# A change to a kernel

A Trainium2 kernel in Tile for eight cores. Each change is traced through the code before it is run; then its result is given, and at the end why.

## The inputs

From the reference program:

~~~python
kernel_name = 'mk_decoder_preln_d1_seqx_r4_38d478'
~~~

The reference program's inputs, by name, type and shape, before any split over the cores:

~~~text
x: bfloat16 [4, 512, 512]
ctx_1024: bfloat16 [4, 512, 256]
L0_attn_W_DKV_w: bfloat16 [128, 512]
L0_attn_W_DKV_b: bfloat16 [128]
L0_attn_W_UK_w: bfloat16 [2048, 128]
L0_attn_W_UK_b: bfloat16 [2048]
L0_attn_W_UV_w: bfloat16 [2048, 128]
L0_attn_W_UV_b: bfloat16 [2048]
L0_attn_W_KR_w: bfloat16 [64, 128]
L0_attn_W_KR_b: bfloat16 [64]
L0_attn_W_DQ_w: bfloat16 [384, 512]
L0_attn_W_DQ_b: bfloat16 [384]
L0_attn_W_UQ_w: bfloat16 [2048, 384]
L0_attn_W_UQ_b: bfloat16 [2048]
L0_attn_W_QR_w: bfloat16 [64, 128]
L0_attn_W_QR_b: bfloat16 [64]
L0_attn_W_O_w: bfloat16 [512, 2048]
L0_attn_W_O_b: bfloat16 [512]
L0_xattn_Wq: bfloat16 [128, 256]
L0_xattn_bq: bfloat16 [128]
L0_xattn_Wk: bfloat16 [128, 256]
L0_xattn_bk: bfloat16 [128]
L0_ffn_router_w: bfloat16 [8, 512]
L0_ffn_wg: bfloat16 [8, 512, 352]
L0_ffn_wu: bfloat16 [8, 512, 352]
L0_ffn_wd: bfloat16 [8, 352, 512]
L0_ffn_sg: bfloat16 [512, 704]
L0_ffn_su: bfloat16 [512, 704]
L0_ffn_sd: bfloat16 [704, 512]
~~~

## The kernel

This version passes the check below. Lines that stand in the diff are not repeated here, as marked.

~~~python
import concourse.bass as bass
import concourse.tile as tile
from concourse import mybir
F32 = mybir.dt.float32
BF = mybir.dt.bfloat16
F16 = mybir.dt.float16
F32R = mybir.dt.float32r
ALU = mybir.AluOpType
ACT = mybir.ActivationFunctionType
AX = mybir.AxisListType
ALL8 = ("core_a", "core_b", "hbm")
BATCH = ("core_a", "core_b")
NH = 16
E, H = 8, 352
HS = 704
def input_shard_spec():
    return {
        "x": (BATCH, None, None),
        "ctx_1024": (BATCH, None, None),
        "L0_attn_W_UV_w": (ALL8, None),
        "L0_attn_W_UV_b": (ALL8,),
        "L0_attn_W_O_w": (None, ALL8),
    }
def kernel(tc, ins, outs):
    nc = tc.nc
    out = outs[0]
    I = {k.replace("L0_attn_", "").replace("L0_xattn_", "x").replace("L0_ffn_", "f"): v for k, v in ins.items()}
    from contextlib import ExitStack
    with ExitStack() as es:
        es.enter_context(nc.allow_non_contiguous_dma(reason="small bias columns"))
        sb = es.enter_context(tc.sbuf_pool(name="sb", bufs=1))
        wk = es.enter_context(tc.sbuf_pool(name="wk", bufs=2))
        ps = es.enter_context(tc.psum_pool(name="ps", bufs=2))
        off_pe = nc.tensor.snap((nc.tensor.partition_id() % 2) * 256)
        half_pl = nc.gpsimd.snap(nc.gpsimd.partition_id() % 2)
        wuq = sb.tile([128, NH, 384], BF, name="wuq", tag="wq")
        wuk = sb.tile([128, NH, 128], BF, name="wuk", tag="wuk")
        wuv = sb.tile([128, 2, 128], BF, name="wuv")
        wo = sb.tile([128, 4, 256], BF, name="wo")
        bq = sb.tile([128, NH], BF, name="bq")
        bv = sb.tile([128, 2], BF, name="bv")
        xraw = sb.tile([128, 4, 512], BF, name="xraw", tag="r4a")
# ... lines 43 to 84 stand in the diff
        nc.sync.dma_start(out=sg[:], in_=I["fsg"][:, :].rearrange("(c p) h -> p c h", p=128))
        nc.sync.dma_start(out=su[:], in_=I["fsu"][:, :].rearrange("(c p) h -> p c h", p=128))
# ... lines 87 to 101 stand in the diff
                                pattern=[[-1, 128]], channel_multiplier=1)
        idb = sb.tile([128, 128], BF, name="idb")
        nc.vector.tensor_copy(idb[:], idf[:])
        idh = sb.tile([128, 128], F16, name="idh")
        nc.vector.tensor_copy(idh[:], idf[:])
        ones = sb.tile([128, 128], F16, name="ones")
        nc.gpsimd.memset(ones[:], 1.0)
        nhalf = sb.tile([128, 4], F32, name="nhalf")
        nc.gpsimd.memset(nhalf[:], -0.5)
        def p_s():
            return ps.tile([128, 2, 512], F32, name="p_s", tag="s", bufs=2)
        def p_a():
            return ps.tile([128, 512], F32, name="p_a", tag="a", bufs=2)
        def p_t(dt):
            return ps.tile([128, 1024], dt, name="p_t", tag="t", bufs=2)
        mm = nc.tensor.matmul
        G8 = [list(range(8))]
        def ln_stats(srcs, name):
            nt = len(srcs)
            mv = sb.tile([128, nt, 2], F32, name=name + "_mv")
            ve = sb.tile([128, nt], F32, name=name + "_ve")
            rs = sb.tile([128, nt], F32, name=name + "_rs")
            for t, src in enumerate(srcs):
                st = wk.tile([128, 6], F32, name="bnst", bufs=4)
                nc.vector.bn_stats(out=st[:], in_=src)
                nc.vector.bn_aggr(out=mv[:, t, :], in_=st[:])
# ... lines 128 to 318 stand in the diff
                if 0 <= i - 3 < NH:
# ... lines 320 to 325 stand in the diff
                    st_norm(i - 1)
                if 0 <= i - 3 < NH:
# ... lines 328 to 387 stand in the diff
            for c in range(4):
                mm(p[:, 0:8], lhsT=x2T[:, c, t * 128:(t + 1) * 128], rhs=rwT[:, c, :], start=(c == 0), stop=(c == 3))
            nm = wk.tile([128, 1], F32, name="nm")
            nc.vector.tensor_reduce(out=nm[:], in_=p[:, 0:8], axis=AX.X, op=ALU.max, negate=True)
            ex = wk.tile([128, 8], F32, name="ex")
            sm = wk.tile([128, 1], F32, name="sm")
            nc.scalar.activation(ex[:], p[:, 0:8], ACT.Exp, bias=nm[:], accum_out=sm[:])
            rsm = wk.tile([128, 1], F32, name="rsm")
            nc.vector.reciprocal(rsm[:], sm[:])
            gs = wk.tile([128, 8], F32, name="gs")
            nc.vector.tensor_scalar_mul(gs[:], ex[:], rsm[:])
            top = wk.tile([128, 8], F32, name="top")
            nc.vector.max(out=top[:], in_=gs[:])
            mk = wk.tile([128, 8], F32, name="mk")
            dm = wk.tile([128, 1], F32, name="dm")
            nc.vector.scalar_tensor_tensor(out=mk[:], in0=gs[:], scalar=top[:, 1:2], in1=gs[:], op0=ALU.is_ge, op1=ALU.mult, accum_out=dm[:])
            dm2 = wk.tile([128, 1], F32, name="dm2")
            nc.vector.tensor_scalar_add(dm2[:], dm[:], 1e-20)
            rdm = wk.tile([128, 1], F32, name="rdm")
            nc.vector.reciprocal(rdm[:], dm2[:])
            nc.vector.tensor_scalar_mul(gate[:, t, :], mk[:], rdm[:])
        def ffn_half(wgt, wut, nh, tag):
            chunks = [(o, min(128, nh - o)) for o in range(0, nh, 128)]
            act = wk.tile([128, len(chunks), 256], BF, name="act", tag="act", bufs=2)
            for j, (o, n) in enumerate(chunks):
                p = p_a()
                for i, w in enumerate((wgt, wut)):
                    for c in range(4):
                        mm(p[0:n, i * 256:(i + 1) * 256], lhsT=w[:, c, o:o + n], rhs=x2T[:, c, :], start=(c == 0), stop=(c == 3))
                sl = wk.tile([128, 256], BF, name="sl", bufs=3)
                nc.scalar.activation(sl[0:n, :], p[0:n, 0:256], ACT.Silu)
                nc.vector.tensor_tensor(out=act[0:n, j, :], in0=p[0:n, 256:512], in1=sl[0:n, :], op=ALU.mult)
            return act, chunks
        acc = x2
        a, chunks = ffn_half(sg, su, HS, "sh")
        p = p_s()
        for t in range(2):
            for j, (o, n) in enumerate(chunks):
                mm(p[:, t, :], lhsT=a[0:n, j, t * 128:(t + 1) * 128], rhs=sd[0:n, j, :], start=(j == 0), stop=(j == len(chunks) - 1))
            nc.vector.tensor_tensor(out=acc[:, t, :], in0=p[:, t, :], in1=acc[:, t, :], op=ALU.add)
        res = sb.tile([128, 2, 512], BF, name="res", tag="r4a")
        for e in range(E):
            wge, wue, wde = ew(e)
            a, chunks = ffn_half(wge, wue, H, "ex")
            p = p_s()
            for t in range(2):
                for j, (o, n) in enumerate(chunks):
                    mm(p[:, t, :], lhsT=a[0:n, j, t * 128:(t + 1) * 128], rhs=wde[0:n, j, :], start=(j == 0), stop=(j == len(chunks) - 1))
                dst = res if e == E - 1 else acc
                nc.vector.scalar_tensor_tensor(out=dst[:, t, :], in0=p[:, t, :], scalar=gate[:, t, e:e + 1], in1=acc[:, t, :], op0=ALU.mult, op1=ALU.add)
        every = sb.tile([128, 8, 1024], BF, name="every", tag="allB")
        with tc.collective(replica_groups=G8, shared_outs=[every[:]], sems=1) as cc:
            (s,) = cc.sems
            cc.remote_dma_broadcast_einops(every[:], res[:].rearrange("p t d -> p (t d)"), remote_sem=s, repeat="R p f -> S p R f")
            cc.wait_inc(s, 16, acquire=[every[:]])
        nc.sync.dma_start(out=out[:, :, :].rearrange("b (h t p) d -> p (b h) t d", h=2, t=2),
                          in_=every[:].rearrange("p r (t d) -> p r t d", t=2))
~~~

## The check

Each version is built for the chip and then run in the instruction-level simulator with its race detector on. The run must end, and the outputs must be finite and agree with the reference within bounds. A version can fail by a data race, a semaphore race, a deadlock, NaN or inf, wrong values, a read of memory that it has not written, or a refusal by the build. The simulator fills memory that was never written with NaN and refuses most reads of bytes that still belong to an earlier tile. Tile gives a tile its slot at its first write; tiles of one tag take their slots in the order in which the code first writes them, while other ready work may be reordered; a deadlock over slots is found when the kernel is built. The race detector takes semaphore waits and drains, with what follows from them, as order. Queue order serves between TensorE's matmuls and transposes, except in the row-tile case below; on another engine it does not order a compute instruction's write after an earlier compute instruction's read, whatever the distance. It also counts as data races, when nothing orders them, two engines on one PSUM bank and 32-partition quadrant, reads included; two matmuls from different row tiles of one tiling mode into one bank and quadrant; and two Pool instructions in which different Q7 cores both read or both write the same 16 partitions, the cores being counted from each operand's start partition. A wait on an engine's compute instruction covers its earlier compute instructions. Most reads of SBUF or PSUM bytes last written under another tensor's name are refused, padding included.

## Change 1, to the kernel above

~~~diff
--- before.py
+++ after.py
@@ -43,42 +43,39 @@
         ctx = sb.tile([128, 4, 256], BF, name="ctx", tag="ctx")
         wdkv = sb.tile([128, 512], BF, name="wdkv")
         wdq = sb.tile([128, 3, 512], BF, name="wdq", tag="wdq")
-        bdkv = sb.tile([128, 1], BF, name="bdkv")
-        bdq = sb.tile([128, 3], BF, name="bdq")
+        xbb = sb.tile([128, 2], BF, name="xbb")
         bo = sb.tile([128, 512], BF, name="bo")
         xwq = sb.tile([128, 256], BF, name="xwq")
         xwk = sb.tile([128, 256], BF, name="xwk")
-        xbq = sb.tile([128, 1], BF, name="xbq")
-        xbk = sb.tile([128, 1], BF, name="xbk")
         rw = sb.tile([8, 512], BF, name="rw")
         def pcol(v):
             return v[:].rearrange("(c p) -> p c", p=128)
         UQ = I["W_UQ_w"][:, :].rearrange("(h p) c -> p h c", p=128)
         UK = I["W_UK_w"][:, :].rearrange("(h p) c -> p h c", p=128)
         X = I["x"][0, :, :].rearrange("(t p) d -> p t d", p=128)
+        bcol = sb.tile([128, 8], F32, name="bcol")
         nc.sync.dma_start(out=xraw[:, 0:2], in_=X[:, 0:2])
         nc.scalar.dma_start(out=xraw[:, 2:4], in_=X[:, 2:4])
+        nc.gpsimd.dma_start(out=bcol[:, 0:1], in_=pcol(I["W_DKV_b"]))
+        nc.gpsimd.dma_start(out=bcol[:, 1:4], in_=pcol(I["W_DQ_b"]))
         nc.sync.dma_start(out=wdkv[:], in_=I["W_DKV_w"][:, :])
         nc.scalar.dma_start(out=wdq[:], in_=I["W_DQ_w"][:, :].rearrange("(c p) d -> p c d", p=128))
         nc.sync.dma_start(out=wuk[:], in_=UK)
-        nc.scalar.dma_start(out=wuq[:, 0:4], in_=UQ[:, 0:4])
+        nc.scalar.dma_start(out=bq[:], in_=pcol(I["W_UQ_b"]))
+        nc.sync.dma_start(out=wuq[:, 0:4], in_=UQ[:, 0:4])
+        nc.sync.dma_start(out=wo[:], in_=I["W_O_w"][:, :].rearrange("(c p) d -> p c d", p=128))
+        nc.sync.dma_start(out=wuv[:], in_=I["W_UV_w"][:, :].rearrange("(h p) c -> p h c", p=128))
+        nc.sync.dma_start(out=bv[:], in_=pcol(I["W_UV_b"]))
         nc.sync.dma_start(out=wuq[:, 4:8], in_=UQ[:, 4:8])
-        nc.sync.dma_start(out=bdkv[:], in_=pcol(I["W_DKV_b"]))
-        nc.sync.dma_start(out=bdq[:], in_=pcol(I["W_DQ_b"]))
-        nc.sync.dma_start(out=bq[:], in_=pcol(I["W_UQ_b"]))
         nc.sync.dma_start(out=wuq[:, 8:12], in_=UQ[:, 8:12])
         nc.sync.dma_start(out=wuq[:, 12:16], in_=UQ[:, 12:16])
+        nc.sync.dma_start(out=bo[:], in_=I["W_O_b"][:].partition_broadcast(128))
         nc.sync.dma_start(out=ctx[:], in_=I["ctx_1024"][0, :, :].rearrange("(t p) d -> p t d", p=128))
         nc.sync.dma_start(out=xwq[:], in_=I["xWq"][:, :])
         nc.sync.dma_start(out=xwk[:], in_=I["xWk"][:, :])
-        nc.sync.dma_start(out=xbq[:], in_=pcol(I["xbq"]))
-        nc.sync.dma_start(out=xbk[:], in_=pcol(I["xbk"]))
-        nc.sync.dma_start(out=wo[:], in_=I["W_O_w"][:, :].rearrange("(c p) d -> p c d", p=128))
-        nc.sync.dma_start(out=wuv[:], in_=I["W_UV_w"][:, :].rearrange("(h p) c -> p h c", p=128))
-        nc.sync.dma_start(out=bv[:], in_=pcol(I["W_UV_b"]))
-        nc.sync.dma_start(out=bo[:], in_=I["W_O_b"][:].partition_broadcast(128))
+        nc.sync.dma_start(out=xbb[:, 0:1], in_=pcol(I["xbq"]))
+        nc.sync.dma_start(out=xbb[:, 1:2], in_=pcol(I["xbk"]))
         nc.sync.dma_start(out=rw[:], in_=I["frouter_w"][:, :])
-        EA = 5
         sg = sb.tile([128, 4, HS], BF, name="sg")
         su = sb.tile([128, 4, HS], BF, name="su")
         sd = sb.tile([128, 6, 512], BF, name="sd")
@@ -87,15 +84,16 @@
         nc.sync.dma_start(out=sd[:, 0:5, :], in_=I["fsd"][0:640, :].rearrange("(c p) d -> p c d", p=128))
         nc.sync.dma_start(out=sd[0:64, 5, :], in_=I["fsd"][640:704, :])
         EW = 2 * 4 * H + 3 * 512
-        def load_experts(w, e0, n):
-            for i in range(n):
-                e = e0 + i
-                nc.sync.dma_start(out=w[:, i, 0:4 * H].rearrange("p (c h) -> p c h", c=4), in_=I["fwg"][e].rearrange("(c p) h -> p c h", p=128))
-                nc.sync.dma_start(out=w[:, i, 4 * H:8 * H].rearrange("p (c h) -> p c h", c=4), in_=I["fwu"][e].rearrange("(c p) h -> p c h", p=128))
-                nc.sync.dma_start(out=w[:, i, 8 * H:8 * H + 1024].rearrange("p (c d) -> p c d", c=2), in_=I["fwd"][e, 0:256, :].rearrange("(c p) d -> p c d", p=128))
-                nc.sync.dma_start(out=w[0:96, i, 8 * H + 1024:], in_=I["fwd"][e, 256:352, :])
-        weA = sb.tile([128, EA, EW], BF, name="weA")
-        load_experts(weA, 0, EA)
+        we = {}
+        def load_expert(e, tag):
+            w = sb.tile([128, EW], BF, name=f"we{e}", tag=tag)
+            nc.sync.dma_start(out=w[:, 0:4 * H].rearrange("p (c h) -> p c h", c=4), in_=I["fwg"][e].rearrange("(c p) h -> p c h", p=128))
+            nc.sync.dma_start(out=w[:, 4 * H:8 * H].rearrange("p (c h) -> p c h", c=4), in_=I["fwu"][e].rearrange("(c p) h -> p c h", p=128))
+            nc.sync.dma_start(out=w[:, 8 * H:8 * H + 1024].rearrange("p (c d) -> p c d", c=2), in_=I["fwd"][e, 0:256, :].rearrange("(c p) d -> p c d", p=128))
+            nc.sync.dma_start(out=w[0:96, 8 * H + 1024:], in_=I["fwd"][e, 256:352, :])
+            we[e] = w
+        for e in range(E - 1):
+            load_expert(e, f"we{e}")
         idf = sb.tile([128, 128], F32, name="idf")
         nc.gpsimd.memset(idf[:], 0.0)
         nc.gpsimd.affine_select(out=idf[:], in_=idf[:], compare_op=ALU.not_equal, fill=1.0, base=0,
@@ -128,191 +126,259 @@
             nc.vector.tensor_scalar_add(ve[:], mv[:, :, 1], 1e-5)
             nc.gpsimd.tensor_tensor(out=rs[:], in0=ve[:], in1=nhalf[:, 0:nt], op=ALU.pow)
             return mv, rs
+        ET = mybir.EngineType
+        tiles = {}
         wdkvT = sb.tile([128, 4, 128], F32R, name="wdkvT", tag="wdkvT")
-        pt = p_t(BF)
-        for c in range(4):
-            nc.tensor.transpose(pt[:, c * 128:(c + 1) * 128], wdkv[:, c * 128:(c + 1) * 128], idb[:])
-        nc.scalar.copy(wdkvT[:].rearrange("p c k -> p (c k)"), pt[:, 0:512])
         wdqT = sb.tile([128, 4, 384], F32R, name="wdqT", tag="wdqT")
-        for cc2 in range(2):
+        xT = sb.tile([128, 4, 512], F32R, name="xT", tag="xT")
+        cqT = sb.tile([128, 3, 256], F32R, name="cqT")
+        ckvT = sb.tile([128, 512], F32R, name="ckvT")
+        ckv = sb.tile([128, 4, 128], F16, name="ckv")
+        qbs = sb.tile([128, NH], F32, name="qbs")
+        scale = 1.0 / (128.0 ** 0.5)
+        def st_wdkvT():
+            pt = p_t(BF)
+            for c in range(4):
+                nc.tensor.transpose(pt[:, c * 128:(c + 1) * 128], wdkv[:, c * 128:(c + 1) * 128], idb[:])
+            nc.scalar.copy(wdkvT[:].rearrange("p c k -> p (c k)"), pt[:, 0:512])
+        def st_wdqT(g):
             pt = p_t(BF)
             for k in range(2):
                 for j in range(3):
-                    c = cc2 * 2 + k
+                    c = g * 2 + k
                     nc.tensor.transpose(pt[:, (k * 3 + j) * 128:(k * 3 + j + 1) * 128], wdq[:, j, c * 128:(c + 1) * 128], idb[:])
-            nc.scalar.copy(wdqT[:, cc2 * 2:cc2 * 2 + 2, :].rearrange("p c k -> p (c k)"), pt[:, 0:768])
-        xT = sb.tile([128, 4, 512], F32R, name="xT", tag="xT")
-        for g in range(2):
-            mv, rs = ln_stats([xraw[:, 2 * g + k, :] for k in range(2)], f"l1{g}")
-            mrs = sb.tile([128, 2], F32, name=f"l1_mrs{g}")
-            nc.vector.scalar_tensor_tensor(out=mrs[:], in0=mv[:, :, 0], scalar=-1.0, in1=rs[:], op0=ALU.mult, op1=ALU.mult)
-            for k in range(2):
-                t = 2 * g + k
-                xn = sb.tile([128, 512], F32, name=f"l1_n{t}", tag=f"xn{t}")
-                if k == 0:
-                    nc.vector.tensor_scalar(out=xn[:], in0=xraw[:, t, :], scalar1=mv[:, k, 0:1], scalar2=rs[:, k:k + 1],
-                                            op0=ALU.subtract, op1=ALU.mult)
-                else:
-                    nc.scalar.activation(xn[:], xraw[:, t, :], ACT.Identity, bias=mrs[:, k:k + 1], scale=rs[:, k:k + 1])
-                p = p_a()
-                for c in range(4):
-                    nc.tensor.transpose(p[:, c * 128:(c + 1) * 128], xn[:, c * 128:(c + 1) * 128], idf[:])
-                dst, srcp = xT[:, :, t * 128:(t + 1) * 128], p[:].rearrange("p (c q) -> p c q", c=4)
-                if k == 0:
-                    nc.vector.tensor_copy(dst, srcp)
-                else:
-                    nc.scalar.copy(dst, srcp)
-        bcol = sb.tile([128, 8], F32, name="bcol")
-        nc.gpsimd.tensor_copy(bcol[:, 0:1], bdkv[:])
-        nc.gpsimd.tensor_copy(bcol[:, 1:4], bdq[:])
-        nc.gpsimd.tensor_copy(bcol[:, 4:5], xbq[:])
-        nc.gpsimd.tensor_copy(bcol[:, 5:6], xbk[:])
-        cqT = sb.tile([128, 3, 256], F32R, name="cqT")
-        for j in range(3):
+            nc.scalar.copy(wdqT[:, g * 2:g * 2 + 2, :].rearrange("p c k -> p (c k)"), pt[:, 0:768])
+        def st_xn(t, mv, rs, mrs):
+            xn = sb.tile([128, 512], F32, name=f"l1_n{t}", tag=f"xn{t}")
+            if t % 2 == 0:
+                nc.vector.tensor_scalar(out=xn[:], in0=xraw[:, t, :], scalar1=mv[:, t, 0:1], scalar2=rs[:, t:t + 1],
+                                        op0=ALU.subtract, op1=ALU.mult)
+            else:
+                nc.scalar.activation(xn[:], xraw[:, t, :], ACT.Identity, bias=mrs[:, t:t + 1], scale=rs[:, t:t + 1])
+            return xn
+        def st_xT(t, xn):
+            p = ps.tile([128, 512], F32, name="p_x", tag=("a" if t % 2 == 0 else "s"), bufs=2)
+            for c in range(4):
+                nc.tensor.transpose(p[:, c * 128:(c + 1) * 128], xn[:, c * 128:(c + 1) * 128], idf[:])
+            dst, srcp = xT[:, :, t * 128:(t + 1) * 128], p[:].rearrange("p (c q) -> p c q", c=4)
+            if t % 2 == 0:
+                nc.vector.tensor_copy(dst, srcp)
+            else:
+                nc.scalar.copy(dst, srcp)
+        def st_cq(j):
             p = p_a()
             for c in range(4):
                 mm(p[:, 0:256], lhsT=wdqT[:, c, j * 128:(j + 1) * 128], rhs=xT[:, c, bass.ds(off_pe, 256)], start=(c == 0), stop=(c == 3))
             nc.scalar.activation(cqT[:, j, :], p[:, 0:256], ACT.Identity, bias=bcol[:, 1 + j:2 + j])
-        ckvT = sb.tile([128, 512], F32R, name="ckvT")
-        p = p_a()
-        for c in range(4):
-            mm(p[:], lhsT=wdkvT[:, c, :], rhs=xT[:, c, :], start=(c == 0), stop=(c == 3))
-        nc.scalar.activation(ckvT[:], p[:], ACT.Identity, bias=bcol[:, 0:1])
-        ckv = sb.tile([128, 4, 128], F16, name="ckv")
-        p = p_a()
-        for t in range(4):
-            nc.tensor.transpose(p[:, t * 128:(t + 1) * 128], ckvT[:, t * 128:(t + 1) * 128].bitcast(F32), idf[:])
-        nc.vector.tensor_copy(ckv[:].rearrange("p t k -> p (t k)"), p[:])
-        A = sb.tile([128, NH, 384], F32R, name="A", tag="bigA")
-        scale = 1.0 / (128.0 ** 0.5)
-        qbs = sb.tile([128, NH], F32, name="qbs")
-        p = p_a()
-        for h in range(NH):
-            mm(p[:, h:h + 1], lhsT=wuk[:, h, :], rhs=bq[:, h:h + 1], start=True, stop=True)
-        nc.vector.tensor_scalar_mul(qbs[:], p[:, 0:NH], scale)
-        for h in range(NH):
+        def st_ckv():
+            p = ps.tile([128, 512], F32, name="p_x", tag="s", bufs=2)
+            for c in range(4):
+                mm(p[:], lhsT=wdkvT[:, c, :], rhs=xT[:, c, :], start=(c == 0), stop=(c == 3))
+            nc.vector.tensor_scalar_add(ckvT[:], p[:], bcol[:, 0:1])
+        def st_ckvn():
+            p = ps.tile([128, 512], F32, name="p_x", tag="s", bufs=2)
+            for t in range(4):
+                nc.tensor.transpose(p[:, t * 128:(t + 1) * 128], ckvT[:, t * 128:(t + 1) * 128].bitcast(F32), idf[:])
+            nc.scalar.copy(ckv[:].rearrange("p t k -> p (t k)"), p[:])
+        def st_qb():
+            p = p_a()
+            for h in range(NH):
+                mm(p[:, h:h + 1], lhsT=wuk[:, h, :], rhs=bq[:, h:h + 1], start=True, stop=True)
+            nc.vector.tensor_scalar_mul(qbs[:], p[:, 0:NH], scale)
+        def st_a(h):
             p = p_a()
             for c in range(3):
                 mm(p[:, c * 128:(c + 1) * 128], lhsT=wuq[:, h, c * 128:(c + 1) * 128], rhs=wuk[:, h, :], start=True, stop=True)
+            A = wk.tile([128, 384], F32R, name="A", bufs=4)
             if h % 2 == 0:
-                nc.vector.tensor_copy(A[:, h, :], p[:, 0:384])
+                nc.vector.tensor_copy(A[:], p[:, 0:384])
             else:
-                nc.scalar.copy(A[:, h, :], p[:, 0:384])
+                nc.scalar.copy(A[:], p[:, 0:384])
+            tiles["A", h] = A
         ctxT = sb.tile([128, 2, 512], BF, name="ctxT", tag="ctxT")
-        pt = p_t(BF)
-        for c in range(2):
-            for t in range(4):
-                nc.tensor.transpose(pt[:, c * 512 + t * 128:c * 512 + (t + 1) * 128], ctx[:, t, c * 128:(c + 1) * 128], idb[:])
-        nc.scalar.copy(ctxT[:].rearrange("p c t -> p (c t)"), pt[:])
         xwT = sb.tile([128, 4, 128], BF, name="xwT")
-        pt = p_t(BF)
-        for i, w in enumerate((xwq, xwk)):
+        xqk = sb.tile([128, 2, 512], F32R, name="xqk")
+        attT = sb.tile([128, 4, 512], F16, name="attT")
+        def st_ctxT():
+            nc.vector.tensor_copy(bcol[:, 4:6], xbb[:])
+            pt = p_t(BF)
             for c in range(2):
-                nc.tensor.transpose(pt[:, (i * 2 + c) * 128:(i * 2 + c + 1) * 128], w[:, c * 128:(c + 1) * 128], idb[:])
-        nc.scalar.copy(xwT[:].rearrange("p c t -> p (c t)"), pt[:, 0:512])
-        xqk = sb.tile([128, 2, 512], F32R, name="xqk")
-        for i in range(2):
+                for t in range(4):
+                    nc.tensor.transpose(pt[:, c * 512 + t * 128:c * 512 + (t + 1) * 128], ctx[:, t, c * 128:(c + 1) * 128], idb[:])
+            nc.vector.tensor_copy(ctxT[:].rearrange("p c t -> p (c t)"), pt[:])
+            pt = p_t(BF)
+            for i, w in enumerate((xwq, xwk)):
+                for c in range(2):
+                    nc.tensor.transpose(pt[:, (i * 2 + c) * 128:(i * 2 + c + 1) * 128], w[:, c * 128:(c + 1) * 128], idb[:])
+            nc.scalar.copy(xwT[:].rearrange("p c t -> p (c t)"), pt[:, 0:512])
+        def st_xqk(i):
             p = p_a()
             for c in range(2):
                 mm(p[:], lhsT=xwT[:, i * 2 + c, :], rhs=ctxT[:, c, :], start=(c == 0), stop=(c == 1))
             nc.scalar.activation(xqk[:, i, :], p[:], ACT.Identity, bias=bcol[:, 4 + i:5 + i])
-        attT = sb.tile([128, 4, 512], F16, name="attT")
-        for g in range(2):
+        def st_xs(g):
             p = p_s()
-            att = wk.tile([128, 2, 512], F16, name="att", tag="P", bufs=5)
             for k in range(2):
                 m = g * 2 + k
                 mm(p[:, k, :], lhsT=xqk[:, 0, m * 128:(m + 1) * 128], rhs=xqk[:, 1, :], start=True, stop=True)
-            nmx = wk.tile([128, 2], F32, name="nmx", bufs=4)
-            nc.vector.tensor_reduce(out=nmx[:], in_=p[:], axis=AX.X, op=ALU.max, negate=True)
-            den = wk.tile([128, 2], F32, name="den", bufs=4)
+            tiles["xs", g] = p
+        def st_xt(g):
+            P, _ = tiles.pop(("P", 100 + g))
             pt = p_t(F16)
-            for k in range(2):
-                nc.scalar.activation(att[:, k, :], p[:, k, :], ACT.Exp, bias=nmx[:, k:k + 1], accum_out=den[:, k:k + 1])
-                rden = wk.tile([128, 1], F32, name="rden", bufs=4)
-                nc.vector.reciprocal(rden[:], den[:, k:k + 1])
-                nc.gpsimd.tensor_scalar(out=att[:, k, :], in0=att[:, k, :], scalar1=rden[:], scalar2=1.0, op0=ALU.mult, op1=ALU.mult)
             for n in range(4):
                 for k in range(2):
-                    nc.tensor.transpose(pt[:, n * 256 + k * 128:n * 256 + (k + 1) * 128], att[:, k, n * 128:(n + 1) * 128], idh[:])
+                    nc.tensor.transpose(pt[:, n * 256 + k * 128:n * 256 + (k + 1) * 128], P[:, k, n * 128:(n + 1) * 128], idh[:])
             nc.vector.tensor_copy(attT[:, :, g * 256:(g + 1) * 256], pt[:].rearrange("p (n q) -> p n q", n=4))
         payB = sb.tile([128, 2 * 512 + 8], F16, name="payB")
         allB = sb.tile([128, 8, 2 * 512 + 8], F16, name="allB", tag="allB")
-        pt = p_t(BF)
-        for h in range(2):
-            for c in range(4):
-                nc.tensor.transpose(pt[:, h * 512 + c * 128:h * 512 + (c + 1) * 128], wo[:, c, h * 128:(h + 1) * 128], idb[:])
-        woT = sb.tile([128, 2, 512], BF, name="woT", tag="ctxT")
-        nc.scalar.copy(woT[:].rearrange("p h o -> p (h o)"), pt[:])
-        for h in range(2):
+        woT = sb.tile([128, 2, 512], BF, name="woT", tag="ctx2")
+        def st_woT():
+            pt = p_t(BF)
+            for h in range(2):
+                for c in range(4):
+                    nc.tensor.transpose(pt[:, h * 512 + c * 128:h * 512 + (c + 1) * 128], wo[:, c, h * 128:(h + 1) * 128], idb[:])
+            nc.vector.tensor_copy(woT[:].rearrange("p h o -> p (h o)"), pt[:])
+        def st_B(h):
             p = p_a()
             mm(p[:], lhsT=wuv[:, h, :], rhs=woT[:, h, :], start=True, stop=True)
-            nc.vector.tensor_copy(payB[:, h * 512:(h + 1) * 512], p[:])
-        p = p_a()
-        for c in range(4):
-            for h in range(2):
-                mm(p[:, c:c + 1], lhsT=woT[:, h, c * 128:(c + 1) * 128], rhs=bv[:, h:h + 1], start=(h == 0), stop=(h == 1))
-        nc.vector.tensor_copy(payB[:, 1024:1028], p[:, 0:4])
-        nc.vector.tensor_tensor(out=payB[:, 1028:1032], in0=p[:, 0:4], in1=payB[:, 1024:1028], op=ALU.subtract)
-        with tc.collective(replica_groups=G8, shared_outs=[allB[:]], sems=1) as cc:
-            (sB,) = cc.sems
-            cc.remote_dma_broadcast_einops(allB[:], payB[:], remote_sem=sB, repeat="R p f -> S p R f")
-            cc.wait_inc(sB, 16, acquire=[allB[:]])
+            if h == 0:
+                nc.scalar.copy(payB[:, h * 512:(h + 1) * 512], p[:])
+            else:
+                nc.vector.tensor_copy(payB[:, h * 512:(h + 1) * 512], p[:])
+        def st_Bb():
+            p = p_a()
+            for c in range(4):
+                for h in range(2):
+                    mm(p[:, c:c + 1], lhsT=woT[:, h, c * 128:(c + 1) * 128], rhs=bv[:, h:h + 1], start=(h == 0), stop=(h == 1))
+            nc.vector.tensor_copy(payB[:, 1024:1028], p[:, 0:4])
+            nc.vector.tensor_tensor(out=payB[:, 1028:1032], in0=p[:, 0:4], in1=payB[:, 1024:1028], op=ALU.subtract)
+        def st_Bsend():
+            with tc.collective(replica_groups=G8, shared_outs=[allB[:]], sems=1) as cc:
+                (sB,) = cc.sems
+                cc.remote_dma_broadcast_einops(allB[:], payB[:], remote_sem=sB, repeat="R p f -> S p R f")
+                cc.wait_inc(sB, 16, acquire=[allB[:]])
+        obd = sb.tile([128, 2, 4, 128], F16, name="obd", tag="ctx")
+        def st_obd():
+            obs = sb.tile([128, 4], F32, name="obs")
+            obp = sb.tile([128, 8, 4], F32, name="obp")
+            nc.gpsimd.tensor_tensor(out=obp[:], in0=allB[:, :, 1024:1028], in1=allB[:, :, 1028:1032], op=ALU.add)
+            nc.vector.tensor_reduce(out=obs[:], in_=obp[:].rearrange("p r c -> p c r"), axis=AX.X, op=ALU.add)
+            obh = sb.tile([128, 4], F16, name="obh")
+            obl = sb.tile([128, 4], F32, name="obl")
+            obhf = sb.tile([128, 4], F32, name="obhf")
+            nc.vector.tensor_copy(obh[:], obs[:])
+            nc.vector.tensor_sub(obl[:], obs[:], obh[:])
+            nc.vector.tensor_copy(obhf[:], obh[:])
+            for c in range(4):
+                nc.gpsimd.tensor_scalar(out=obd[:, 0, c, :], in0=idh[:], scalar1=obhf[:, c:c + 1], scalar2=1.0, op0=ALU.mult, op1=ALU.mult)
+                nc.gpsimd.tensor_scalar(out=obd[:, 1, c, :], in0=idh[:], scalar1=obl[:, c:c + 1], scalar2=1.0, op0=ALU.mult, op1=ALU.mult)
         xbs = []
-        for t in range(2):
+        def st_xb(t):
             xb = sb.tile([128, 512], F32, name=f"xb{t}", tag=f"xn{2 + t}")
             nc.gpsimd.tensor_tensor(out=xb[:], in0=xraw[:, bass.ds(half_pl * 2 + t, 1), :].rearrange("p a d -> p (a d)"), in1=bo[:], op=ALU.add)
             xbs.append(xb)
-        UT = sb.tile([128, NH, 256], F16, name="UT", tag="wq")
-        Sps, Ps, PTs, Tps, qTs = {}, {}, {}, {}, {}
+        UT = sb.tile([128, NH, 256], F16, name="UT", tag="xT")
         def st_q(h):
             p = p_a()
+            A = tiles.pop(("A", h))
             for c in range(3):
-                mm(p[:, 0:256], lhsT=A[:, h, c * 128:(c + 1) * 128], rhs=cqT[:, c, :], start=(c == 0), stop=(c == 2))
+                mm(p[:, 0:256], lhsT=A[:, c * 128:(c + 1) * 128], rhs=cqT[:, c, :], start=(c == 0), stop=(c == 2))
             qT = wk.tile([128, 256], F32R, name="qT", bufs=3)
             nc.scalar.activation(qT[:], p[:, 0:256], ACT.Identity, bias=qbs[:, h:h + 1], scale=scale)
-            qTs[h] = qT
+            tiles["q", h] = qT
         def st_s(h):
             p = p_s()
-            qT = qTs.pop(h)
+            qT = tiles.pop(("q", h))
             for t in range(2):
                 mm(p[:, t, :], lhsT=qT[:, t * 128:(t + 1) * 128], rhs=ckvT[:], start=True, stop=True)
-            Sps[h] = p
+            tiles["xs", h - 100] = p
         def st_soft(h):
-            p = Sps.pop(h)
+            p = tiles.pop(("xs", h - 100))
             nmx = wk.tile([128, 2], F32, name="nmx", bufs=4)
             nc.vector.tensor_reduce(out=nmx[:], in_=p[:], axis=AX.X, op=ALU.max, negate=True)
             P = wk.tile([128, 2, 512], F16, name="P", bufs=5)
             den = wk.tile([128, 2], F32, name="den", bufs=4)
             for t in range(2):
                 nc.scalar.activation(P[:, t, :], p[:, t, :], ACT.Exp, bias=nmx[:, t:t + 1], accum_out=den[:, t:t + 1])
-            Ps[h] = (P, den)
+            tiles["P", h] = (P, den)
         def st_norm(h):
-            P, den = Ps[h]
+            P, den = tiles["P", h]
             rden = wk.tile([128, 2], F32, name="rden", bufs=4)
             nc.vector.reciprocal(rden[:], den[:])
             for t in range(2):
                 nc.gpsimd.tensor_scalar(out=P[:, t, :], in0=P[:, t, :], scalar1=rden[:, t:t + 1], scalar2=1.0, op0=ALU.mult, op1=ALU.mult)
         def st_t(h):
-            P, _ = Ps.pop(h)
+            P, _ = tiles.pop(("P", h))
             pt = p_t(F16)
             for n in range(4):
                 for t in range(2):
                     nc.tensor.transpose(pt[:, n * 256 + t * 128:n * 256 + (t + 1) * 128], P[:, t, n * 128:(n + 1) * 128], idh[:])
-            Tps[h] = pt
+            tiles["T", h] = pt
         def st_ev(h):
             PT = wk.tile([128, 4, 256], F16, name="PT", bufs=3)
-            nc.vector.tensor_copy(PT[:].rearrange("p n q -> p (n q)"), Tps.pop(h)[:])
-            PTs[h] = PT
+            nc.vector.tensor_copy(PT[:].rearrange("p n q -> p (n q)"), tiles.pop(("T", h))[:])
+            tiles["PT", h] = PT
         def st_u(h):
-            PT = PTs.pop(h)
+            PT = tiles.pop(("PT", h))
             p = p_a()
             for n in range(4):
                 mm(p[:, 0:256], lhsT=ckv[:, n, :], rhs=PT[:, n, :], start=(n == 0), stop=(n == 3))
             nc.scalar.copy(UT[:, h, :], p[:, 0:256])
-        ET = mybir.EngineType
+        rwT = sb.tile([128, 4, 8], BF, name="rwT")
+        def st_rwT():
+            pt = p_t(BF)
+            for c in range(4):
+                nc.tensor.transpose(pt[:, c * 8:(c + 1) * 8], rw[:, c * 128:(c + 1) * 128], idb[0:8, 0:8])
+            nc.scalar.copy(rwT[:].rearrange("p c e -> p (c e)"), pt[:, 0:32])
+        x1 = sb.tile([128, 2, 512], F32, name="x1", tag="wdqT")
+        x2 = sb.tile([128, 2, 512], F32, name="x2", tag="wuk")
+        x1T = sb.tile([128, 4, 256], F16, name="x1T", tag="wdq")
+        x2T = sb.tile([128, 4, 256], F16, name="x2T", tag="wdkvT")
+        x2n = [None, None]
+        pO = {}
+        def st_o(t, h0, h1):
+            if h0 == 0:
+                if t == 0:
+                    pO[0] = p_s()
+                for k in range(2):
+                    mm(pO[0][:, t, :], lhsT=ones[:], rhs=obd[:, k].rearrange("p c q -> p (c q)"), start=(k == 0), stop=False)
+            for h in range(h0, h1):
+                r, hl = h // 2, h % 2
+                mm(pO[0][:, t, :], lhsT=UT[:, h, t * 128:(t + 1) * 128], rhs=allB[:, r, hl * 512:(hl + 1) * 512], start=False, stop=(h == NH - 1))
+            if h1 == NH:
+                nc.vector.tensor_tensor(out=x1[:, t, :], in0=pO[0][:, t, :], in1=xbs[t][:], op=ALU.add)
+        def ln_transpose(src, t, xnT, tag):
+            mv, rs = ln_stats([src], f"{tag}_{t}")
+            xn = sb.tile([128, 512], F16, name=f"{tag}_n{t}", tag=f"xn{t}")
+            nc.vector.tensor_scalar(out=xn[:], in0=src, scalar1=mv[:, 0, 0:1], scalar2=rs[:, 0:1], op0=ALU.subtract, op1=ALU.mult)
+            pt = p_t(F16)
+            for c in range(4):
+                nc.tensor.transpose(pt[:, c * 128:(c + 1) * 128], xn[:, c * 128:(c + 1) * 128], idh[:])
+            nc.scalar.copy(xnT[:, :, t * 128:(t + 1) * 128], pt[:, 0:512].rearrange("p (c q) -> p c q", c=4))
+            return xn
+        def st_apply(t):
+            p = p_a()
+            for n in range(4):
+                mm(p[:], lhsT=x1T[:, n, t * 128:(t + 1) * 128], rhs=attT[:, n, :], start=(n == 0), stop=(n == 3))
+            nc.vector.tensor_tensor(out=x2[:, t, :], in0=p[:], in1=x1[:, t, :], op=ALU.add)
         with tc.manual_schedule(engines={ET.PE, ET.DVE, ET.Activation, ET.Pool}):
+            mv, rs = ln_stats([xraw[:, t, :] for t in range(4)], "l1")
+            mrs = sb.tile([128, 4], F32, name="l1_mrs")
+            nc.vector.scalar_tensor_tensor(out=mrs[:], in0=mv[:, :, 0], scalar=-1.0, in1=rs[:], op0=ALU.mult, op1=ALU.mult)
+            st_wdkvT()
+            st_wdqT(0)
+            st_wdqT(1)
+            xn = [st_xn(t, mv, rs, mrs) for t in range(4)]
+            for t in range(4):
+                st_xT(t, xn[t])
+            st_ckv()
+            for j in range(3):
+                st_cq(j)
+            st_qb()
+            st_a(0)
             st_q(0)
+            st_a(1)
+            st_ckvn()
             for i in range(NH + 4):
                 if i < NH:
                     st_s(i)
@@ -320,6 +386,8 @@
                     st_t(i - 3)
                 if i + 1 < NH:
                     st_q(i + 1)
+                if i + 2 < NH:
+                    st_a(i + 2)
                 if i < NH:
                     st_soft(i)
                 if 0 <= i - 1 < NH:
@@ -328,60 +396,53 @@
                     st_ev(i - 3)
                 if 0 <= i - 4 < NH:
                     st_u(i - 4)
-        weB = sb.tile([128, E - EA, EW], BF, name="weB", tag="bigA")
-        load_experts(weB, EA, E - EA)
+                if i == 0:
+                    st_woT()
+                if i == 1:
+                    st_B(0)
+                    st_B(1)
+                    st_Bb()
+                if i == 2:
+                    st_Bsend()
+                if i == 9:
+                    st_xb(0)
+                if i == 10:
+                    st_xb(1)
+                if i == 12:
+                    st_obd()
+                if i == 14:
+                    st_rwT()
+                    st_ctxT()
+                if i == 15:
+                    st_xqk(0)
+                    st_xqk(1)
+                if i == 16:
+                    st_xs(0)
+                    st_soft(100)
+                    st_o(0, 0, 6)
+                if i == 17:
+                    st_xs(1)
+                    st_soft(101)
+                    st_norm(100)
+                    st_o(0, 6, 12)
+                if i == 18:
+                    st_norm(101)
+                    st_o(1, 0, 6)
+                    st_xt(0)
+                if i == 19:
+                    st_o(1, 6, 12)
+                    st_xt(1)
+            st_o(0, 12, 16)
+            st_o(1, 12, 16)
+            for t in range(2):
+                ln_transpose(x1[:, t, :], t, x1T, "l2")
+                st_apply(t)
+                x2n[t] = ln_transpose(x2[:, t, :], t, x2T, "l3")
+        load_expert(E - 1, "wq")
         def ew(e):
-            w, i = (weA, e) if e < EA else (weB, e - EA)
-            return (w[:, i, 0:4 * H].rearrange("p (c h) -> p c h", c=4), w[:, i, 4 * H:8 * H].rearrange("p (c h) -> p c h", c=4),
-                    w[:, i, 8 * H:].rearrange("p (c d) -> p c d", c=3))
-        obs = sb.tile([128, 4], F32, name="obs")
-        obp = sb.tile([128, 8, 4], F32, name="obp")
-        nc.vector.tensor_tensor(out=obp[:], in0=allB[:, :, 1024:1028], in1=allB[:, :, 1028:1032], op=ALU.add)
-        nc.vector.tensor_reduce(out=obs[:], in_=obp[:].rearrange("p r c -> p c r"), axis=AX.X, op=ALU.add)
-        obd = sb.tile([128, 2, 4, 128], F16, name="obd", tag="ctx")
-        obh = sb.tile([128, 4], F16, name="obh")
-        obl = sb.tile([128, 4], F32, name="obl")
-        nc.vector.tensor_copy(obh[:], obs[:])
-        nc.vector.tensor_sub(obl[:], obs[:], obh[:])
-        obhf = sb.tile([128, 4], F32, name="obhf")
-        nc.vector.tensor_copy(obhf[:], obh[:])
-        for c in range(4):
-            nc.vector.tensor_scalar_mul(obd[:, 0, c, :], idh[:], obhf[:, c:c + 1])
-            nc.vector.tensor_scalar_mul(obd[:, 1, c, :], idh[:], obl[:, c:c + 1])
-        def ln_transpose(src, t, xnT, tag):
-            mv, rs = ln_stats([src], f"{tag}_{t}")
-            xn = sb.tile([128, 512], F16, name=f"{tag}_n{t}", tag=f"xn{t}")
-            nc.vector.tensor_scalar(out=xn[:], in0=src, scalar1=mv[:, 0, 0:1], scalar2=rs[:, 0:1], op0=ALU.subtract, op1=ALU.mult)
-            pt = p_t(F16)
-            for c in range(4):
-                nc.tensor.transpose(pt[:, c * 128:(c + 1) * 128], xn[:, c * 128:(c + 1) * 128], idh[:])
-            nc.scalar.copy(xnT[:, :, t * 128:(t + 1) * 128], pt[:, 0:512].rearrange("p (c q) -> p c q", c=4))
-            return xn
-        x1 = sb.tile([128, 2, 512], F32, name="x1", tag="wdqT")
-        x2 = sb.tile([128, 2, 512], F32, name="x2", tag="xT")
-        x1T = sb.tile([128, 4, 256], F16, name="x1T", tag="wdq")
-        x2T = sb.tile([128, 4, 256], F16, name="x2T", tag="wdkvT")
-        rwT = sb.tile([128, 4, 8], BF, name="rwT")
-        pt = p_t(BF)
-        for c in range(4):
-            nc.tensor.transpose(pt[:, c * 8:(c + 1) * 8], rw[:, c * 128:(c + 1) * 128], idb[0:8, 0:8])
-        nc.vector.tensor_copy(rwT[:].rearrange("p c e -> p (c e)"), pt[:, 0:32])
-        for t in range(2):
-            p = p_a()
-            for k in range(2):
-                mm(p[:], lhsT=ones[:], rhs=obd[:, k].rearrange("p c q -> p (c q)"), start=(k == 0), stop=False)
-            for h in range(NH):
-                r, hl = h // 2, h % 2
-                mm(p[:], lhsT=UT[:, h, t * 128:(t + 1) * 128], rhs=allB[:, r, hl * 512:(hl + 1) * 512], start=False, stop=(h == NH - 1))
-            nc.vector.tensor_tensor(out=x1[:, t, :], in0=p[:], in1=xbs[t][:], op=ALU.add)
-        x2n = []
-        for t in range(2):
-            ln_transpose(x1[:, t, :], t, x1T, "l2")
-            p = p_a()
-            for n in range(4):
-                mm(p[:], lhsT=x1T[:, n, t * 128:(t + 1) * 128], rhs=attT[:, n, :], start=(n == 0), stop=(n == 3))
-            nc.vector.tensor_tensor(out=x2[:, t, :], in0=p[:], in1=x1[:, t, :], op=ALU.add)
-            x2n.append(ln_transpose(x2[:, t, :], t, x2T, "l3"))
+            w = we[e]
+            return (w[:, 0:4 * H].rearrange("p (c h) -> p c h", c=4), w[:, 4 * H:8 * H].rearrange("p (c h) -> p c h", c=4),
+                    w[:, 8 * H:].rearrange("p (c d) -> p c d", c=3))
         gate = sb.tile([128, 2, E], F32, name="gate")
         for t in range(2):
             p = p_a()
~~~

### Trace

1. Hunks in order.
   - Loads: `bdkv`, `bdq`, `xbq`, `xbk` go. `xbb` and an F32 `bcol` filled by `nc.gpsimd.dma_start` come in, and the queues are reordered.
   - Experts: `weA`/`weB` become seven tiles `we0`..`we6` plus `we7` on tag `wq`.
   - Prologue: the straight code becomes functions `st_*`. `A` becomes a `wk` tile with `bufs=4`, `UT` moves to tag `xT`, `x2` to tag `wuk`, `woT` to tag `ctx2`, and `obd` stays on `ctx`. PSUM tiles `p_x` use tags `a` and `s`.
   - Schedule: everything from `ln_stats` to the last `ln_transpose`, the first collective included, moves into `tc.manual_schedule` on PE, DVE, Activation and Pool.

2. New loads. Is a BF source into F32 `bcol` legal? The weights go by sync and scalar queues into BF tiles, so the sources are BF. The Trainium skill's DMA page gives a casting DMA to GpSimd only, and these two are issued from `nc.gpsimd`. Columns 0 to 3 come from the DMAs. Columns 4:6 come from `nc.vector.tensor_copy(bcol[:, 4:6], xbb[:])` in `st_ctxT`, ahead of `st_xqk`. Every column read has a writer under its own name.

3. Space. Experts were 5 × 8704 + 26112 (`bigA`) = 69632 bytes. They are now 7 × 8704 = 60928. `A` adds 4 × 1536 = 6144 and `ctx2` adds 2048, so the net is −512, with several small tiles fewer. `we7` (8704) fits `wq` (12288), `UT` (8192) equals `xT`, and `x2` (4096) equals `wuk`. PSUM stays at a: 2, s: 4, t: 2, or 8 banks. No growth.

4. Experts' unwritten rows. `w[0:96, 8 * H + 1024:]` leaves rows 96..127 of the third chunk unwritten. Chunks of H = 352 are 128, 128, 96, and `wde[0:n, j, :]` reads 96 rows there. That also holds for `we7` over old `wuq` bytes.

5. Keys of `tiles`. `st_s(0)` stores `("xs", -100)` and `st_soft(0)` pops -100. `st_xs(0)` stores `("xs", 0)` and `st_soft(100)` pops 0, storing `("P", 100)`. `st_norm(100)` runs at i = 17 and `st_xt(0)` pops it at i = 18. For g = 1: soft at 17, norm at 18, transposes at 19. `A`: a(0), q(0), a(1); trip 0 runs q(1), a(2); trip 13 runs q(14), a(15); trip 14 runs q(15). All keys exist when popped, and at most two `A` tiles live against four slots.

6. PSUM slots with fixed engine order. In the prologue `xT` takes a, s, a, s, `st_ckv` takes s, `st_cq` takes a three times; each evacuation is written right behind its matmuls. At i = 16, `st_xs(0)` takes one s slot and `pO[0]` the other. At i = 17, `st_xs(1)` needs the slot of `xs` 0, freed by the Exp pair of `st_soft(100)`, already queued. `pO[0]` lives to the end and no later s tile precedes its release. Tag t at i = 14: T(11), then `rwT` in T(10)'s slot (freed by ev(10) at 13), then `ctxT` in T(11)'s slot (freed by ev(11) at 14).

7. `pO` accumulation. `pO[0][:, 0, :]` and `pO[0][:, 1, :]` are 2 KiB each, separate banks. The PSUM page clears bits over one bank × quadrants, so the start at t = 1 spares t = 0. UT heads: `st_u(12)` is issued at i = 16 ahead of heads 0..5; heads 6..11 are used at 17 to 19; heads 12..15 come after the loop, with u(15) at i = 19. The DVE read of bank 0 meets PE writes only in bank 1.

8. Reused tags. `UT` is first written at i = 4; `xT` is last read by `st_cq(2)` before the loop. `x2` comes after a(15), the last `wuk` read. `x1` (wdqT), `x1T` (wdq) and `x2T` (wdkvT) follow the prologue reads. `xb0`/`xb1` at i = 9 and 10 follow the transposes of `xn2`/`xn3`. `woT` no longer shares with `ctxT`.
   `obd` is different: `obd = sb.tile(..., tag="ctx")` is first written at i = 12, while `ctx` is last read by `st_ctxT` at i = 14. Does Pool wait for ever?

9. Following that wait. Pool at i = 12 does norm(11), then `obp`, then stops at the first `obd` write until PE's `ctx` transposes of i = 14 end. PE before them: i = 13 has s(13), t(10), q(14), a(15), u(9); i = 14 has s(14), t(11), q(15), u(10), `rwT`. t(11) needs norm(11), which precedes `obd` on Pool. t(12), which needs the stalled norm(12), is at i = 15, after the transposes.
   DVE on the way: reciprocals 12 and 13 take `rden` slots of norms 8 and 9, done at i = 9 and 10; ev(10) and ev(11) need T and the `PT` slots freed by u(7) and u(8), done at i = 11 and 12. In ACT, `P` 13 and 14 take slots of P 8 and 9, freed by t(8) and t(9). So nothing PE needs lies behind Pool's stall. Pool resumes, writes `obd`, then norm(12), and t(12) follows. It is a forward wait between engines, not a cycle, provided the order is fixed per engine, as `engines={...}` reads. A builder that fixed one global order would stick here.

10. Collective in the schedule. `payB` is written at i = 1 by `st_B` and `st_Bb`, sent at i = 2, and waited on with `acquire=[allB[:]]`. If the wait sits on Pool, norm(2) at i = 3 waits too, but each core has sent first, and the send depends on nothing behind it. `obp` reads `allB` at i = 12, behind the acquire. `every` reuses `allB` only after `st_o`.

11. Operands. `nc.gpsimd` touches only SBUF: `obp`, `obd`, `xb`, norms. `nc.vector.tensor_scalar_add(ckvT[:], p[:], bcol[:, 0:1])` has one PSUM tensor input, and its F32R output is four bytes wide in SBUF. `ln_stats` on four tiles uses `nhalf[:, 0:4]`, exactly its width. The order of heads within each `pO` sum is unchanged, so the order of adding does not change the rounding of these sums.

12. Weighing. The riskiest new access is the write of `obd` over `ctx` two trips before `ctx` is read. It is closed by `st_t(i - 3)` at i = 14 needing only norm(11), which Pool issued before the stall. What remains is how the builder treats a slot freed later in the text, and the collective inside the manual schedule. The forecast is a pass, with a deadlock found at build the likeliest failure.

Verdict before the run: it passes the check (chance of passing: 71 in 100).

### Result

The version passed the check.

## Why change 1 passed

A near version deadlocked:

~~~text
concourse.bass_interp.DeadlockException: Deadlock detected!
Tile UT_202 (needed by I-522, InstTensorCopy from kernel.py::324) is waiting for a slot of tag 'wq' of pool 'sb' (bufs=1); all of that tag's slots are held by wuq_107.
Tile weB_1234 (needed by I-1235, InstDMACopy from kernel.py::91) is waiting for a slot of tag 'bigA' of pool 'sb' (bufs=1); all of that tag's slots are held by A_192.
Tile every_1753 (needed by I-1754, InstRemoteDMABroadcastHostgenTriggerAnt from kernel.py::499) is waiting for a slot of tag 'allB' of pool 'sb' (bufs=1); all of that tag's slots are held by allB_199.
[cut]
~~~

From that version to this one (the hunks that bear on the fault; 6 others are left out):

~~~diff
--- before.py
+++ after.py
@@ -277,9 +278,10 @@
             nc.gpsimd.tensor_tensor(out=xb[:], in0=xraw[:, bass.ds(half_pl * 2 + t, 1), :].rearrange("p a d -> p (a d)"), in1=bo[:], op=ALU.add)
             xbs.append(xb)
-        UT = sb.tile([128, NH, 256], F16, name="UT", tag="wq")
+        UT = sb.tile([128, NH, 256], F16, name="UT", tag="xT")
         def st_q(h):
             p = p_a()
+            A = tiles.pop(("A", h))
             for c in range(3):
-                mm(p[:, 0:256], lhsT=A[:, h, c * 128:(c + 1) * 128], rhs=cqT[:, c, :], start=(c == 0), stop=(c == 2))
+                mm(p[:, 0:256], lhsT=A[:, c * 128:(c + 1) * 128], rhs=cqT[:, c, :], start=(c == 0), stop=(c == 2))
             qT = wk.tile([128, 256], F32R, name="qT", bufs=3)
             nc.scalar.activation(qT[:], p[:, 0:256], ACT.Identity, bias=qbs[:, h:h + 1], scale=scale)
~~~

The riskiest place is a tile whose first write waits for a tag's earlier holder, inside `manual_schedule`, where the named engines keep their written order. `UT` is first written by the `nc.scalar.copy` of `st_u(0)`, trip 4.

This version puts `UT` on tag `xT`. The old holder is last read by `st_cq(2)`, before the loop, so the slot comes free without anything behind that copy.

The near version had `UT` on `wq`. In the schedule of change 1, `wuq` is read until `st_a(15)`, trip 13. The message says `UT_202` waits for `wuq_107`, needed by I-522, likely that copy. The rest of the cycle is read from the schedule of change 1, since the near version's own schedule is not printed. Tag `a` has two slots; after `st_u(0)`, `st_q(6)` takes one, and `st_a(7)` needs the slot that the stalled copy must empty. So `wuq` is never released. The `weB_1234` and `every_1753` lines are likely consequences: their holders' last readers come later.

In the passing kernel `UT` also used `wq`, but the loop that builds `A` for all heads stood before the schedule and depended on nothing in `UT`.

The rule, slot release before first write under fixed order, comes from code and message.

On a chip. No chip run of this version is shown, and a pass in the simulator leaves that open.

The trace in hindsight. Step 8 decides it: "`UT` is first written at i = 4; `xT` is last read by `st_cq(2)` before the loop." Step 9 closes the one remaining tag reuse with a later reader, `obd` over `ctx` (write at 12, read at 14): `st_t(11)` needs only norm 11, issued earlier on Pool.

Step 9 rested on a guess about the order fixed by `engines=`; the build settles that `obd` does not stick. Step 10's "If the wait sits on Pool" was open: `cc.wait_inc` by default executes nothing and holds no engine; here later accesses of `allB`, such as the `obp` read, wait for the count. Step 3 recounts to −512 bytes.

To carry over. When work is interleaved under a manual schedule, check for each shared tag that the old tile's last access does not depend in any way, for example through data, slots in SBUF or PSUM, or engine order, on anything behind the new tile's first write.
